# A change to a kernel

A Trainium2 kernel in raw Bass. Each change is traced through the code before it is run; then its result is given, and at the end why.

## The inputs

From the reference program:

~~~python
kernel_name = 'mk_perceiver_d2_seqx_r4_5ff850'
~~~

The reference program's inputs, by name, type and shape:

~~~text
x: float32 [64, 32, 256]
ctx_1024: float32 [64, 257, 256]
mask_BxSxS2_ik1: int32 [64, 32, 257]
L0_xattn_wq: float32 [256, 256]
L0_xattn_wk: float32 [256, 256]
L0_xattn_wv: float32 [256, 256]
L0_xattn_w_out: float32 [256, 256]
L0_attn_W1: float32 [256, 1536]
L0_attn_b1: float32 [1536]
L0_attn_W2: float32 [512, 256]
L0_attn_b2: float32 [256]
L0_attn_init_h: float32 [512]
L0_ffn_Wg: float32 [256, 8]
L0_ffn_W1: float32 [8, 256, 1024]
L0_ffn_b1: float32 [8, 1024]
L0_ffn_W2: float32 [8, 1024, 256]
L0_ffn_b2: float32 [8, 256]
L0_ffn_Ws1: float32 [256, 1024]
L0_ffn_bs1: float32 [1024]
L0_ffn_Ws2: float32 [1024, 256]
L0_ffn_bs2: float32 [256]
L1_xattn_wq: float32 [256, 256]
L1_xattn_bq: float32 [256]
L1_xattn_wk: float32 [256, 256]
L1_xattn_bk: float32 [256]
L1_xattn_wv: float32 [256, 256]
L1_xattn_bv: float32 [256]
L1_attn_Wq: float32 [256, 256]
L1_attn_bq: float32 [256]
L1_attn_Wk: float32 [256, 256]
L1_attn_bk: float32 [256]
L1_attn_Wv: float32 [256, 256]
L1_attn_bv: float32 [256]
L1_ffn_gate_w: float32 [16, 256]
L1_ffn_gate_bias: float32 [16]
L1_ffn_w1: float32 [16, 192, 256]
L1_ffn_w2: float32 [16, 256, 192]
L1_ffn_w3: float32 [16, 192, 256]
L1_ffn_ws1: float32 [192, 256]
L1_ffn_ws2: float32 [256, 192]
L1_ffn_ws3: float32 [192, 256]
~~~

## The kernel

This version passes the check below. Parts that the changes do not touch are left out, as marked.

~~~python
from contextlib import ExitStack
import numpy as np
import concourse.bass as bass
from concourse import mybir
F32 = mybir.dt.float32
BF16 = mybir.dt.bfloat16
F16 = mybir.dt.float16
I32 = mybir.dt.int32
U32 = mybir.dt.uint32
ALU = mybir.AluOpType
ACT = mybir.ActivationFunctionType
AX = mybir.AxisListType
P = 128
B, S, D = 64, 32, 256
SK = 257
T = B * S
# ... lines 17 to 33 left out
class Count:
    def __init__(self, sem, credit=0, unit=1):
        self.sem, self.credit, self.unit, self.base = sem, credit, unit, 0
    def at(self, n):
        return (n + self.credit + self.base) * self.unit
    def next(self):
        self.base += 1
# ... lines 41 to 49 left out
    def count(self, name, credit=0, unit=1):
        self.counts.append(Count(self.ctx.enter_context(self.nc.semaphore(name)), credit, unit))
        return self.counts[-1]
def group(g):
    return bass.ds(g * TG, TG)
# ... lines 55 to 57 left out
CONST = {"ident": P, "pair": 2 * S, "repeat": 2 * S, "causal": P, "iota": P, "earlier": 16, "before": P, "token": NT, "spare": SLOT_TILES, "sequence": P // S}
def const_table():
# ... lines 60 to 62 left out
    parts = {
# ... lines 64 to 70 left out
        "token": 1 + p + P * np.arange(NT)[None, :],
# ... lines 72 to 74 left out
    return np.concatenate([np.asarray(parts[n], np.float32) for n in CONST], axis=1)
# ... lines 76 to 102 left out
class Boundary:
    def __init__(self, weights, produce=None, project=None, take=None, fetch=None, prepare=None, rows=False, units=0):
        self.plain, self.split = weights
        self.produce, self.project, self.take = produce, project, take
        self.fetch, self.prepare, self.rows, self.units = fetch, prepare, rows, units
def boundary(k, b):
# ... lines 109 to 113 left out
    with ExitStack() as ctx, nc.Block() as block:
# ... lines 115 to 131 left out
        def _(sp):
# ... lines 133 to 138 left out
            if b.rows:
                for t in range(NT):
                    sp.wait_ge(k.l_low.sem, k.l_low.at(t + 1))
                    sp.dma_start(k.n_rows[t * P:(t + 1) * P, :], row[t % 4][:, :, :].rearrange("p x d -> p (x d)")).then_inc(k.l_rows[t % 4].sem, 16)
# ... lines 143 to 179 left out
        def _(act):
# ... lines 181 to 187 left out
            def high(t):
                act.wait_ge(k.l_normed.sem, k.l_normed.at(t + 1))
                act.wait_ge(k.l_turn.sem, k.l_turn.at(t - 3))
                if b.rows and t >= 4:
# ... lines 192 to 272 left out
    for s, n in ((k.l_added, H if b.produce else 0), (k.l_made, H if b.produce else 0), (k.l_stats, NT), (k.l_varied, H), (k.l_std, H), (k.l_inv, H), (k.l_normed, NT), (k.l_high, NT),
                 (k.l_low, NT), (k.l_turn, NT), (k.l_turned, NT), (k.split_loaded, len(b.split)), (k.split_high, len(pieces)), (k.split_done, len(pieces)), (k.plain_loaded, len(b.plain))):
        s.base += n
    if b.rows:
        for q in range(4):
            k.l_rows[q].base += NT // 4
    k.projected.base += G * b.units
    k.p_taken.base += G * b.units
# ... lines 281 to 306 left out
def heads_attention(k, stage):
# ... lines 308 to 329 left out
    with ExitStack() as ctx:
# ... lines 331 to 350 left out
        with nc.Block() as block:
            @block.sync
            def _(sp):
                def fetch(i, p):
                    b = 2 * i + p
                    sp.wait_ge(k.a_centred.sem, k.a_centred.at(b - 1))
                    sp.dma_start(ctx_t[p][:, :, :], k.dram["ctx_t"][bass.ds(b, 1), :, :].rearrange("o (c p) n -> p (o c) n", p=P)).then_inc(k.a_ctx[p].sem, 16)
                    sp.wait_ge(k.a_maskb.sem, k.a_maskb.at(b - 1))
                    for r in range(4):
                        sp.dma_start(mask_i[p][r * S:(r + 1) * S, :], k.dram["mask"][bass.ds(b, 1), :, :].rearrange("o s n -> (o s) n")).then_inc(k.a_mask[p].sem, 16)
# ... lines 361 to 364 left out
            def _(pe):
# ... lines 366 to 387 left out
                def scores(i, p):
# ... lines 389 to 391 left out
                    for c in range(C):
                        for r in range(4):
                            rows = slice(r * S, (r + 1) * S)
                            pe.matmul(ps[c * 64:(c + 1) * 64, SB + r, 0:SK], k.repeat_bf[rows, :], mask_b[p][rows, :], start=True, stop=False)
                    pe.wait_ge(k.a_kcopied.sem, k.a_kcopied.at(b + 1))
                    pe.wait_ge(k.a_qblk.sem, k.a_qblk.at(b + 1))
                    for c in range(C):
                        for r in range(4):
                            rows = slice(r * S, (r + 1) * S)
                            last = pe.matmul(ps[c * 64:(c + 1) * 64, SB + r, 0:SK], q_blk[p][rows, c, :], k_t[p][rows, c, :], start=False, stop=True)
# ... lines 402 to 502 left out
            def _(pool):
                def queries_and_mask(i, p):
# ... lines 505 to 507 left out
                    q = q_t[:, :, bass.ds(b * S, S)].unsqueeze(2).broadcast_to([P, C, 2, S])
# ... lines 509 to 526 left out
            def _(dve):
# ... lines 528 to 557 left out
                def own(i, p):
# ... lines 559 to 561 left out
                    dve.scalar_tensor_tensor(o_half[:, :, :], both[:, :, 0, :], pair[:, 0:1], v_last[:, :, bass.ds(b, 1)].broadcast_to([P, C, S]), ALU.mult, ALU.add).then_inc(k.a_osum.sem, 1)
                    dve.wait_ge(k.a_osum.sem, k.a_osum.at(b + 1))
                    dve.scalar_tensor_tensor(o_t[:, :, bass.ds(b * S, S)], both[:, :, 1, :], pair[:, S:S + 1], o_half[:, :, :], ALU.mult, ALU.add).then_inc(k.a_own.sem, 1)
# ... lines 565 to 708 left out
class Mixture:
    def __init__(self, n, experts, chosen, blocks, width, shared_weight):
        self.n, self.E, self.K, self.blocks, self.width, self.shared_weight = n, experts, chosen, blocks, width, shared_weight
        self.tiles = T * chosen // P + experts - 1
# ... lines 713 to 717 left out
class Routing:
    def __init__(self, k, mix, ctx):
        self.w = k.sb("r_w", [P, mix.K, NT], ctx=ctx)
        self.choice = k.sb("r_choice", [P, NT, 8], ctx=ctx)
        self.token = k.sb("r_token", [P, mix.tiles], I32, ctx=ctx)
        self.dest = k.sb("r_dest", [P, mix.tiles], I32, ctx=ctx)
        self.expert = k.sb("r_expert", [P, mix.tiles], I32, ctx=ctx)
def route(k, mix, wg, wh, wl, scores, choose, r):
    nc, ps, c_ = k.nc, k.ps, k.c
    E, K, NTL = mix.E, mix.K, mix.tiles
    LB, PB, SB = 7, 6, 5
    with ExitStack() as ctx, nc.Block() as block:
# ... lines 730 to 790 left out
        def _(dve):
# ... lines 792 to 852 left out
            for kk in range(K):
                for t in range(NT):
                    u = kk * NT + t
                    dve.wait_ge(k.m_placed.sem, k.m_placed.at(u - 3))
                    dve.tensor_scalar(hot_lo[u % 4][:, :], iota_h[:, :], lo_f[:, kk, t:t + 1], c_["token"][:, t:t + 1], ALU.is_equal, ALU.mult)
# ... lines 858 to 865 left out
            dve.tensor_scalar(r.token[:, :], row_f[:, 0, :], 1.0, 0.0, ALU.subtract, ALU.max).then_inc(k.m_chain.sem, 1)
# ... lines 867 to 870 left out
    for s, n in ((k.m_logits, 1), (k.m_counted, 1),
                 (k.m_prefixed, 1), (k.m_onehot, NT * K), (k.m_placed, NT * K), (k.m_shift, 1), (k.m_expd, 1), (k.t_cast, mix.blocks),
                 (k.t_wlow, mix.blocks), (k.t_raw[0], (mix.blocks + 1) // 2), (k.t_raw[1], mix.blocks // 2)):
        s.base += n
# ... lines 875 to 877 left out
class Experts:
    def __init__(self, k, eng, mix, r, tiles):
        self.k, self.eng, self.mix, self.r, self.tiles = k, eng, mix, r, tiles
        self.known = {}
    def of(self, s):
        if self.r is None:
            return self.mix.E
        if s not in self.known:
            n = min(AT_ONCE, self.tiles - s)
# ... lines 887 to 891 left out
def first_tiles(k, mix, wh, wl, b1, r=None):
    nc, ps = k.nc, k.ps
    shared = r is None
    N = NT if shared else mix.tiles
# ... lines 896 to 898 left out
    with ExitStack() as ctx, nc.Block() as block:
# ... lines 900 to 904 left out
        else:
            y = [k.sb(f"{name}_y{p}", [P, D], ctx=ctx) for p in range(2)]
            rows = [k.sb(f"rows{b}", [P, 2 * D], F16, ctx=ctx) for b in range(4)]
# ... lines 908 to 913 left out
        def _(pe):
            experts = Experts(k, pe, mix, r, N)
            def turn(s):
                pe.wait_ge(k.t_rows[s % 4].sem, k.t_rows[s % 4].at(s // 4 + 1))
                pe.wait_ge(k.t_xcopied.sem, k.t_xcopied.at(s - 1))
                out = ps[:, XB + s % 2, 0:D].bitcast(F16)
                for x in range(2 * C):
                    last = pe.transpose(out[:, x * P:(x + 1) * P], rows[s % 4][:, x * P:(x + 1) * P], k.ident_h[:, :])
                last.then_inc(k.t_trans.sem, 1)
# ... lines 923 to 964 left out
        def _(act):
            experts = Experts(k, act, mix, r, N)
            def silu(s):
                e = experts.of(s)
                for f in range(FC):
# ... lines 970 to 973 left out
                    last = act.activation(h32[n][:, at:at + P], ps[:, UB + 2 * (s % 2) + n, at:at + P], ACT.Silu, scale=1 / (WS * NS), bias=b1[:, bass.ds(e * FC + f, 1)])
# ... lines 975 to 988 left out
                else:
                    act.wait_ge(k.t_down.sem, k.t_down.at(s + 1))
                    if s >= 2:
                        act.wait_ge(k.t_stored[s % 2].sem, k.t_stored[s % 2].at(s // 2))
                    act.activation(y[s % 2][:, :], ps[:, YB + s % 2, 0:D], ACT.Copy, scale=1 / (WS * HS)).then_inc(k.t_ycopied.sem, 1)
        @block.vector
        def _(dve):
            def take(s):
                dve.wait_ge(k.t_trans.sem, k.t_trans.at(s + 1))
                dve.wait_ge(k.t_up.sem, k.t_up.at(2 * (s - 1)))
                dve.tensor_copy(x_s[s % 2][:, :, :, :].rearrange("p x c n -> p (x c n)"), ps[:, XB + s % 2, 0:D].bitcast(F16)).then_inc(k.t_xcopied.sem, 1)
            def split(s):
                dve.wait_ge(k.t_down.sem, k.t_down.at(s - 1))
                for n in range(2):
                    piece = slice(n * HALF, (n + 1) * HALF)
                    h, high, low = h32[n][:, :], hs[s % 2][0][:, piece], hs[s % 2][1][:, piece]
                    dve.wait_ge(k.t_act.sem, k.t_act.at(2 * s + n + 1))
                    dve.tensor_scalar(high, h, HS, None, ALU.mult).then_inc(k.t_high.sem, 1)
                    dve.wait_ge(k.t_high.sem, k.t_high.at(2 * s + n + 1))
                    dve.scalar_tensor_tensor(low, h, HS, high, ALU.mult, ALU.subtract).then_inc(k.t_low.sem, 1)
            def add(s):
                dve.wait_ge(k.t_down.sem, k.t_down.at(s + 1))
                dve.scalar_tensor_tensor(k.x[:, s, :], ps[:, YB + s % 2, 0:D], mix.shared_weight / (WS * HS), k.x[:, s, :], ALU.mult, ALU.add).then_inc(k.t_ycopied.sem, 1)
            def cast_low(q):
                dve.wait_ge(k.t_cast.sem, k.t_cast.at(q + 1))
                dve.scalar_tensor_tensor(wl[:, q, :], raw[q % 2][:, :], WS, wh[:, q, :], ALU.mult, ALU.subtract).then_inc(k.t_wlow.sem, 1)
            if not shared:
                take(0)
                take(1)
                take(2)
            split(0)
            split(1)
            for s in range(N):
                if not shared and s + 3 < N:
                    take(s + 3)
                if s + 2 < N:
                    split(s + 2)
                if shared:
                    add(s)
                    for q in range(s * F, (s + 1) * F):
                        cast_low(q)
        @block.sync
        def _(sp):
            if shared:
                for q in range(N * F):
                    sp.wait_ge(k.t_wlow.sem, k.t_wlow.at(q - 1))
                    sp.dma_start(raw[q % 2][:, :], k.dram[f"m{mix.n}_w"][q, :, :]).then_inc(k.t_raw[q % 2].sem, 16)
        @block.gpsimd
        def _(pool):
            def gather(s):
                pool.wait_ge(k.t_trans.sem, k.t_trans.at(s - 3))
                pool.indirect_dma_start(rows[s % 4][:, :], None, k.n_rows, bass.IndirectOffsetOnAxis(ap=r.token[:, s:s + 1], axis=0)).then_inc(k.t_rows[s % 4].sem, 16)
            def scatter(s):
                pool.wait_ge(k.t_ycopied.sem, k.t_ycopied.at(s + 1))
                pool.indirect_dma_start(k.y_rows, bass.IndirectOffsetOnAxis(ap=r.dest[:, s:s + 1], axis=0), y[s % 2][:, :], None).then_inc(k.t_stored[s % 2].sem, 16)
            if not shared:
                for s in range(4):
                    gather(s)
                for s in range(N):
                    if s + 4 < N:
                        gather(s + 4)
                    scatter(s)
                for p in range(2):
                    pool.wait_ge(k.t_stored[p].sem, k.t_stored[p].at((N + 1 - p) // 2))
    for s in (k.t_down, k.t_ycopied):
        s.base += N
    for s in (k.t_up, k.t_act, k.t_high, k.t_low):
        s.base += 2 * N
    if shared:
        for s in (k.t_cast, k.t_wlow):
            s.base += N * F
        for p in range(2):
            k.t_raw[p].base += N * F // 2
    else:
        for s in (k.t_trans, k.t_xcopied):
            s.base += N
        for p in range(2):
            k.t_stored[p].base += (N + 1 - p) // 2
        for b in range(4):
            k.t_rows[b].base += (N + 3 - b) // 4
# ... lines 1069 to 1075 stand in the diff
    with ExitStack() as ctx, nc.Block() as block:
        h32 = [k.sb(f"h{b}", [P, 2, P], ctx=ctx) for b in range(4)]
        hs = [k.sb(f"hs{b}", [P, 3, P], F16, ctx=ctx) for b in range(4)]
        raw = [k.sb(f"raw{b}", [P, mix.width], ctx=ctx) for b in range(4)]
# ... lines 1080 to 1085 stand in the diff
            return tuple(x_s[u % 4][:, x, :, :] for x in range(2))
        def casts(u):
            return range(2 * u, 2 * u + 2) if u < 2 else range(u + 2, u + 3) if u + 2 < mix.E else ()
        @block.tensor
        def _(pe):
            shared, routed = Experts(k, pe, mix, None, NT), Experts(k, pe, mix, r, mix.tiles)
            def expert(u):
# ... lines 1093 to 1099 stand in the diff
                    last = pe.transpose(out[:, x * P:(x + 1) * P], rows[s % R][:, x * P:(x + 1) * P], k.ident_h[:, :])
                last.then_inc(k.t_trans.sem, 1)
            def ascend(u, j):
                e, x = expert(u), source(u)
                if j == 0:
                    if u >= NT:
                        pe.wait_ge(k.t_xcopied.sem, k.t_xcopied.at(u - NT + 1))
                    if u == NT:
                        pe.wait_ge(k.t_wlow.sem, k.t_wlow.at(mix.E))
                    pe.wait_ge(k.t_low.sem, k.t_low.at(u - 3))
                products = [(w, a, c) for w, a in three((wh, wl), x) for c in range(C)]
                for n, (w, a, c) in enumerate(products):
                    last = pe.matmul(ps[:, UB + u % 4, j * P:(j + 1) * P], at_block(w, e, c * UP + j * P, P), a[:, c, :], start=(n == 0), stop=(n == len(products) - 1))
                if j == 2:
                    last.then_inc(k.t_up.sem, 1)
            def descend(u, j):
                e, out, h = expert(u), ps[:, YB + u % 2, 0:D], hs[u % 4]
                if j == 0:
                    pe.wait_ge(k.t_low.sem, k.t_low.at(u + 1))
                    if u < NT + 2:
                        pe.wait_ge(k.t_added.sem, k.t_added.at(u - 1))
                    else:
                        pe.wait_ge(k.t_ycopied.sem, k.t_ycopied.at(u - NT - 1))
                    pe.matmul(out, h[:, 0, :], at_block(wh, e, DOWN, D), start=True, stop=False)
                    pe.matmul(out, h[:, 1, :], at_block(wh, e, DOWN, D), start=False, stop=False)
                elif j == 1:
                    pe.matmul(out, h[:, 2, :], at_block(wh, e, DOWN + D, D), start=False, stop=False)
                    pe.matmul(out, h[:, 0, :], at_block(wl, e, DOWN, D), start=False, stop=False)
                else:
                    pe.matmul(out, h[0:REST, 2, :], at_block(wl[0:REST, :, :], e, DOWN + D, D), start=False, stop=True).then_inc(k.t_down.sem, 1)
                    routed.done(u - NT)
            for u in range(2):
                for j in range(3):
                    ascend(u, j)
            for u in range(N):
                if NT <= u + 3 < N:
                    turn(u + 3)
                for j in range(3):
                    if u + 2 < N:
                        ascend(u + 2, j)
                    descend(u, j)
        @block.scalar
        def _(act):
            def take(u):
                s = u - NT
                act.wait_ge(k.t_trans.sem, k.t_trans.at(s + 1))
                act.wait_ge(k.t_up.sem, k.t_up.at(u - 3))
                act.activation(x_s[u % 4][:, :, :, :].rearrange("p x c n -> p (x c n)"), ps[:, XB + s % 2, 0:D].bitcast(F16), ACT.Copy).then_inc(k.t_xcopied.sem, 1)
            def silu(u):
                act.wait_ge(k.t_up.sem, k.t_up.at(u + 1))
                act.wait_ge(k.t_low.sem, k.t_low.at(u - 3))
                act.activation(h32[u % 4][:, :, :].rearrange("p j n -> p (j n)"), ps[:, UB + u % 4, 0:2 * P], ACT.Silu, scale=1 / (WS * NS)).then_inc(k.t_act.sem, 1)
            def cast(e):
                act.wait_ge(k.t_raw[e % 4].sem, k.t_raw[e % 4].at(e // 4 + 1))
                act.activation(wh[:, e, :], raw[e % 4][:, :], ACT.Copy, scale=WS).then_inc(k.t_cast.sem, 1)
            def result(u):
                s = u - NT
                act.wait_ge(k.t_down.sem, k.t_down.at(u + 1))
                if s >= 4:
                    act.wait_ge(k.t_stored[s % 4].sem, k.t_stored[s % 4].at(s // 4))
                act.activation(y[s % 4][:, :], ps[:, YB + u % 2, 0:D], ACT.Copy, scale=1 / (WS * HS)).then_inc(k.t_ycopied.sem, 1)
            silu(0)
            silu(1)
            for u in range(N):
                if NT <= u + 3 < N:
                    take(u + 3)
                if u + 2 < N:
                    silu(u + 2)
                for e in casts(u):
                    cast(e)
                if u >= NT:
                    result(u)
        @block.vector
        def _(dve):
            def gate(u):
                h, z = h32[u % 4], hs[u % 4]
                dve.wait_ge(k.t_down.sem, k.t_down.at(u - 3))
                dve.wait_ge(k.t_act.sem, k.t_act.at(u + 1))
                dve.scalar_tensor_tensor(h[:, 0, :], ps[:, UB + u % 4, 2 * P:3 * P], HS / (WS * NS), h[:, 0, :], ALU.mult, ALU.mult)
                dve.scalar_tensor_tensor(h[0:REST, 1, :], ps[REST:P, UB + u % 4, P:2 * P], HS / (WS * NS), h[0:REST, 1, :], ALU.mult, ALU.mult).then_inc(k.t_gated.sem, 1)
                dve.wait_ge(k.t_gated.sem, k.t_gated.at(u + 1))
                dve.tensor_copy(z[:, 0, :], h[:, 0, :])
                dve.tensor_copy(z[0:REST, 2, :], h[0:REST, 1, :]).then_inc(k.t_high.sem, 1)
                dve.wait_ge(k.t_high.sem, k.t_high.at(u + 1))
                dve.tensor_tensor(z[:, 1, :], h[:, 0, :], z[:, 0, :], ALU.subtract)
                dve.tensor_tensor(z[REST:P, 2, :], h[0:REST, 1, :], z[0:REST, 2, :], ALU.subtract).then_inc(k.t_low.sem, 1)
            def add(u):
                dve.wait_ge(k.t_down.sem, k.t_down.at(u + 1))
                dve.scalar_tensor_tensor(k.x[:, u, :], ps[:, YB + u % 2, 0:D], mix.shared_weight / (WS * HS), k.x[:, u, :], ALU.mult, ALU.add).then_inc(k.t_added.sem, 1)
            def cast_low(e):
                dve.wait_ge(k.t_cast.sem, k.t_cast.at(e + 1))
                dve.scalar_tensor_tensor(wl[:, e, :], raw[e % 4][:, :], WS, wh[:, e, :], ALU.mult, ALU.subtract).then_inc(k.t_wlow.sem, 1)
            gate(0)
            gate(1)
            for u in range(N):
                if u + 2 < N:
                    gate(u + 2)
                if u < NT:
                    add(u)
                for e in casts(u):
                    cast_low(e)
        @block.sync
        def _(sp):
            for e in range(mix.E):
                sp.wait_ge(k.t_wlow.sem, k.t_wlow.at(e - 3))
                sp.dma_start(raw[e % 4][:, :], k.dram[f"m{mix.n}_w"][e, :, :]).then_inc(k.t_raw[e % 4].sem, 16)
        @block.gpsimd
# ... lines 1207 to 1221 stand in the diff
    for s in (k.t_up, k.t_act, k.t_gated, k.t_high, k.t_low, k.t_down):
        s.base += N
    k.t_added.base += NT
    for s in (k.t_cast, k.t_wlow):
        s.base += mix.E
    for s in (k.t_trans, k.t_xcopied, k.t_ycopied):
        s.base += mix.tiles
# ... lines 1229 to 1236 stand in the diff
    CB = 4
    with ExitStack() as ctx, nc.Block() as block:
        y = [k.sb(f"c_y{p}", [P, K, D], ctx=ctx) for p in range(4)]
        if biases is not None:
            cw_t = k.sb("cw_t", [E + 1, T], ctx=ctx)
            hot = k.sb("cw_hot", [P, K, NT, E], ctx=ctx)
            cw = k.sb("cw", [P, NT, E + 1], ctx=ctx)
        @block.sync
        def _(sp):
            chosen = k.y_rows[0:K * T, :].rearrange("(k t p) d -> t p k d", k=K, p=P)
            def store(t):
                sp.wait_ge(k.g_added.sem, k.g_added.at(t + 1))
                sp.dma_start(out[t * P:(t + 1) * P, :], k.x[:, t, :]).then_inc(k.out_stored.sem, 16)
            for t in range(NT):
                sp.wait_ge(k.g_added.sem, k.g_added.at(t - 3))
                sp.dma_start(y[t % 4][:, :, :], chosen[t]).then_inc(k.g_load[t % 4].sem, 16)
                if out is not None and t >= 4:
                    store(t - 4)
            if fetch is not None:
                fetch(sp)
            if out is not None:
                for t in range(NT - 4, NT):
                    store(t)
                sp.wait_ge(k.out_stored.sem, k.out_stored.at(NT))
        if biases is not None:
            @block.tensor
            def _(pe):
                pe.wait_ge(k.m_cw.sem, k.m_cw.at(1))
                for t in range(NT):
                    last = pe.transpose(ps[0:E + 1, t // 4, (t % 4) * P:(t % 4 + 1) * P], cw[:, t, :], c_["ident"])
                last.then_inc(k.m_cwt.sem, 1)
                pe.wait_ge(k.g_weights.sem, k.g_weights.at(1))
                for s in range(NT // 2):
                    pe.wait_ge(k.g_based.sem, k.g_based.at(s - 3))
                    for t in (2 * s, 2 * s + 1):
                        last = pe.matmul(ps[:, CB + s % 4, t % 2 * D:(t % 2 + 1) * D], cw_t[:, t * P:(t + 1) * P], biases[:, :], start=True, stop=True)
                    last.then_inc(k.g_biased.sem, 1)
        @block.vector
        def _(dve):
            if biases is not None:
                dve.memset(cw[:, :, E:E + 1], mix.shared_weight)
                for n in range(K):
                    last = dve.tensor_tensor(hot[:, n, :, :], c_["iota"][:, 0:E].unsqueeze(1).broadcast_to([P, NT, E]), r.choice[:, :, n:n + 1].broadcast_to([P, NT, E]), ALU.is_equal)
                last.then_inc(k.m_chain.sem, 1)
                dve.wait_ge(k.m_chain.sem, k.m_chain.next())
                for n in range(K):
                    last = dve.tensor_tensor(hot[:, n, :, :], hot[:, n, :, :], r.w[:, n, :].unsqueeze(2).broadcast_to([P, NT, E]), ALU.mult)
                last.then_inc(k.m_chain.sem, 1)
                dve.wait_ge(k.m_chain.sem, k.m_chain.next())
                dve.tensor_tensor(cw[:, :, 0:E], hot[:, 0, :, :], hot[:, 1, :, :], ALU.add).then_inc(k.m_cw.sem, 1)
                dve.wait_ge(k.m_cwt.sem, k.m_cwt.at(1))
                dve.tensor_copy(cw_t[:, :].rearrange("e (g n) -> e g n", g=G), ps[0:E + 1, 0:G, :]).then_inc(k.g_weights.sem, 1)
            for t in range(0, NT, 2):
                pair = (t, t + 1)
                if biases is not None:
                    both = k.x[:, t:t + 2, :].rearrange("p t d -> p (t d)")
                    dve.wait_ge(k.g_biased.sem, k.g_biased.at(t // 2 + 1))
                    dve.tensor_tensor(both, both, ps[:, CB + t // 2 % 4, :], ALU.add).then_inc(k.g_based.sem, 1)
                    dve.wait_ge(k.g_based.sem, k.g_based.at(t // 2 + 1))
                for n in range(K):
                    for q in pair:
                        if n == 0:
                            dve.wait_ge(k.g_load[q % 4].sem, k.g_load[q % 4].at(q // 4 + 1))
                        else:
                            dve.wait_ge(k.g_part.sem, k.g_part.at((K - 1) * t + 2 * n - 1 + (q - t)))
                        last = dve.scalar_tensor_tensor(k.x[:, q, :], y[q % 4][:, n, :], r.w[:, n, q:q + 1], k.x[:, q, :], ALU.mult, ALU.add)
                        last.then_inc((k.g_part if n < K - 1 else k.g_added).sem, 1)
    k.g_added.base += NT
    k.g_part.base += (K - 1) * NT
    if biases is not None:
        for s, n in ((k.m_cw, 1), (k.m_cwt, 1), (k.g_weights, 1), (k.g_biased, NT // 2), (k.g_based, NT // 2)):
            s.base += n
    for p in range(4):
        k.g_load[p].base += NT // 4
def at_block(w, q, lo, n):
    size = 2 * w.shape[2]
    octets = w[:, :, :].rearrange("p q n -> p (q n)").bitcast(mybir.dt.uint8)
    return octets[:, bass.ds(q * size + 2 * lo, 2 * n)].bitcast(F16)
def stage_first_mixture_and_attentions(k):
    nc, ps = k.nc, k.ps
    mix = MIX0
    with ExitStack() as stage:
# ... lines 1319 to 1322 left out
        boundary(k, Boundary(weights, rows=True))
# ... lines 1324 to 1363 left out
class Ring:
    SLOTS = 5
    def __init__(self, k, ctx):
        self.k = k
        self.turned = k.sb("b_ctx_t", [P, self.SLOTS, QB, C, SK], ctx=ctx)
        self.rows = k.sb("b_ctx", [P, self.SLOTS, QB, 2, D], ctx=ctx)
# ... lines 1370 to 1373 left out
    def fetch_rows(self, eng, n):
        k, a = self.k, n % self.SLOTS
        rows = k.dram["ctx"][n * QB:(n + 1) * QB, :, :]
        for r in range(2):
            eng.dma_start(self.rows[:, a, :, r, :], rows[:, r * P:(r + 1) * P, :].rearrange("j p d -> p j d")).then_inc(k.b_ctx[a].sem, 16)
        eng.dma_start(self.last[:, a, :], rows[:, 2 * P:SK, :].rearrange("j o d -> j (o d)")).then_inc(k.b_ctx[a].sem, 16)
QB = 4
# ... lines 1381 to 1398 left out
def single_attention(k, stage, qp_t, ring, combine_with):
# ... lines 1400 to 1439 left out
    with ExitStack() as ctx:
# ... lines 1441 to 1452 left out
        with nc.Block() as block:
# ... lines 1454 to 1465 left out
            def _(pe):
# ... lines 1467 to 1483 left out
                def weigh(n):
# ... lines 1485 to 1489 left out
                    for r in range(2):
                        for j in range(QB):
                            last = pe.matmul(ps[j * S:(j + 1) * S, OB + p, 0:D], p_t[p][:, r, j * S:(j + 1) * S], ring.rows[:, a, j, r, :],
# ... lines 1493 to 1681 left out
def stage_second_mixture(k):
    nc, ps = k.nc, k.ps
    mix = MIX1
    with ExitStack() as stage:
        r = Routing(k, mix, stage)
        weights = stage_weights(k, stage, ["L1_ffn_gate_bias"], ["L1_ffn_gate_w_t"])
        boundary(k, Boundary(weights, rows=True))
# ... lines 1689 to 1692 left out
        combine(k, mix, r, out=k.dram["out"])
# ... lines 1694 to 1763 left out
def build(nc, dram):
    with ExitStack() as ctx:
# ... lines 1766 to 1769 left out
        k.n_h, k.n_l = k.n[:, 0, :, :], k.n[:, 1, :, :]
        k.consts = k.sb("consts_sb", [P, sum(CONST.values())])
        k.c, at = {}, 0
        for name, n in CONST.items():
            k.c[name] = k.consts[:, at:at + n]
            at += n
        k.ones_row = k.sb("ones_row", [1, SK])
        k.ones_h = k.sb("ones_h", [P, P], F16)
        k.eps = k.sb("eps", [P, 1])
        k.ident_h = k.sb("ident_h", [P, P], F16)
        k.before_h = k.sb("before_h", [P, P], F16)
        k.ident_bf = k.sb("ident_bf", [P, P], BF16)
        k.repeat_bf = k.sb("repeat_bf", [P, 2 * S], BF16)
        k.causal_bf = k.sb("causal_bf", [P, P], BF16)
        k.w = {}
        k.entered = 0
        k.n_rows = nc.dram_tensor("n_rows", [T, 2 * D], F16, kind="Internal").ap()
        k.y_rows = nc.dram_tensor("y_rows", [K1 * T + SLOT_TILES * P, D], F32, kind="Internal").ap()
        k.l_made = k.count("l_made")
        k.l_added = k.count("l_added", 2)
        k.l_stats = k.count("l_stats")
        k.l_varied = k.count("l_varied")
        k.l_std = k.count("l_std")
        k.l_inv = k.count("l_inv")
        k.l_normed = k.count("l_normed")
        k.l_high = k.count("l_high")
        k.l_low = k.count("l_low")
        k.l_turn = k.count("l_turn", 4)
        k.l_turned = k.count("l_turned", 2)
        k.split_high = k.count("split_high")
        k.split_done = k.count("split_done")
        k.projected = k.count("projected")
        k.p_taken = k.count("p_taken", 4)
        k.ident_ready = k.count("ident_ready")
        k.r_biased = k.count("r_biased")
        k.c_biased = k.count("c_biased")
        k.g_weights = k.count("g_weights")
        k.g_biased = k.count("g_biased")
        k.g_based = k.count("g_based", 4)
        k.a_keys_done = k.count("a_keys_done", 2)
        k.a_kproj = k.count("a_kproj")
        k.a_kcopied = k.count("a_kcopied", 1)
        k.a_vcopied = k.count("a_vcopied", 1)
        k.a_qblk = k.count("a_qblk")
        k.a_maskb = k.count("a_maskb", 2)
        k.a_ptcopied = k.count("a_ptcopied", 2)
        k.a_scored = k.count("a_scored", 2)
        k.a_normed = k.count("a_normed", 2)
        k.a_pt = k.count("a_pt", 4)
        k.a_own = k.count("a_own", 2)
        k.a_out = k.count("a_out", 2)
        k.a_max = k.count("a_max")
        k.a_exp = k.count("a_exp", 4)
        k.a_inv = k.count("a_inv")
        k.a_centred = k.count("a_centred", 2)
        k.a_high = k.count("a_high")
        k.a_low = k.count("a_low", 2)
        k.a_osum = k.count("a_osum")
        k.a_vlast = k.count("a_vlast")
        k.a_vtaken = k.count("a_vtaken")
        k.a_split = k.count("a_split")
        k.r_proj = k.count("r_proj")
        k.r_added = k.count("r_added", 1)
        k.r_scan = k.count("r_scan", 2)
        k.r_out = k.count("r_out", 1)
        k.r_init = k.count("r_init")
        k.r_valued = k.count("r_valued")
        k.r_sig = k.count("r_sig", 2)
        k.r_floor = k.count("r_floor")
        k.r_sum = k.count("r_sum")
        k.r_inv = k.count("r_inv")
        k.r_gates = k.count("r_gates")
        k.r_first = k.count("r_first")
        k.m_chain = k.count("m_chain")
        k.m_logits = k.count("m_logits")
        k.m_counted = k.count("m_counted")
        k.m_prefixed = k.count("m_prefixed")
        k.m_onehot = k.count("m_onehot", 2)
        k.m_placed = k.count("m_placed", 4)
        k.m_shift = k.count("m_shift")
# ... lines 1850 to 1856 stand in the diff
        k.t_high = k.count("t_high", 2)
        k.t_low = k.count("t_low", 4)
        k.t_down = k.count("t_down", 4)
        k.t_ycopied = k.count("t_ycopied", 2)
        k.t_added = k.count("t_added", 2)
        k.t_cast = k.count("t_cast", 2)
        k.t_wlow = k.count("t_wlow", 4)
        k.t_gated = k.count("t_gated")
        k.g_added = k.count("g_added", 8)
        k.g_part = k.count("g_part")
        k.b_scored = k.count("b_scored", 4)
        k.b_out = k.count("b_out", 4)
        k.b_exp = k.count("b_exp", 3)
        k.b_normed = k.count("b_normed", 3)
        k.b_tcopied = k.count("b_tcopied", 2)
        k.b_trans = k.count("b_trans", 2)
        k.b_taken = k.count("b_taken", 2)
        k.b_ocopied = k.count("b_ocopied", 2)
        k.b_oturned = k.count("b_oturned", 2)
        k.b_max = k.count("b_max")
        k.b_inv = k.count("b_inv")
        k.c_valued = k.count("c_valued")
        k.c_top = k.count("c_top")
        k.c_scored = k.count("c_scored")
        k.c_vcopied = k.count("c_vcopied", 2)
        k.c_exp = k.count("c_exp", 3)
        k.c_normed = k.count("c_normed", 3)
        k.c_tcopied = k.count("c_tcopied", 2)
        k.c_trans = k.count("c_trans", 3)
        k.c_taken = k.count("c_taken", 2)
        k.c_out = k.count("c_out", 4)
        k.c_max = k.count("c_max")
        k.c_inv = k.count("c_inv")
        k.consts_loaded = k.count("consts_loaded", unit=16)
        k.plain_loaded = k.count("plain_loaded", unit=16)
        k.split_loaded = k.count("split_loaded", unit=16)
        k.out_stored = k.count("out_stored", unit=16)
        k.a_last = k.count("a_last", unit=16)
        k.m_bias = k.count("m_bias", unit=16)
        k.a_ctx = [k.count(f"a_ctx{p}", unit=16) for p in range(2)]
        k.a_mask = [k.count(f"a_mask{p}", unit=16) for p in range(2)]
        k.t_raw = [k.count(f"t_raw{p}", unit=16) for p in range(4)]
        k.l_rows = [k.count(f"l_rows{p}", unit=16) for p in range(4)]
        k.b_ctx_t = [k.count(f"b_ctx_t{p}", unit=16) for p in range(Ring.SLOTS)]
        k.b_ctx = [k.count(f"b_ctx{p}", unit=16) for p in range(Ring.SLOTS)]
        k.g_load = [k.count(f"g_load{p}", unit=16) for p in range(4)]
        k.t_rows = [k.count(f"t_rows{p}", unit=16) for p in range(8)]
        k.t_stored = [k.count(f"t_stored{p}", unit=16) for p in range(4)]
        k.x_loaded = [k.count(f"x_loaded{g}", unit=16) for g in range(G)]
        start(k)
        stages = [stage_heads_and_recurrence, stage_first_mixture_and_attentions, stage_second_mixture]
        for s in STAGES:
            k.stage = stages[s].__name__
            k.first = s == STAGES[0]
            stages[s](k)
def columns(a):
    return np.ascontiguousarray(a.reshape(-1, P).T)
def lay_out(i):
    T_ = np.transpose
    a = {
        "x": i["x"].reshape(T, D), "consts": const_table(),
        "ctx_t": T_(i["ctx_1024"], (0, 2, 1)), "ctx_last_t": i["ctx_1024"][:, SK - 1, :].T, "ctx": i["ctx_1024"], "mask": i["mask_BxSxS2_ik1"],
        "L0_xattn_wq_t": i["L0_xattn_wq"].T, "L0_xattn_wk_t": i["L0_xattn_wk"].T, "L0_xattn_wv_t": i["L0_xattn_wv"].T,
        "L0_xattn_wout_t": i["L0_xattn_w_out"].T,
        "L0_attn_W1": i["L0_attn_W1"], "L0_attn_W2": i["L0_attn_W2"], "L0_ffn_Wg": i["L0_ffn_Wg"],
        "L1_xattn_wq": i["L1_xattn_wq"], "L1_xattn_wk_t": i["L1_xattn_wk"].T, "L1_xattn_wv": i["L1_xattn_wv"],
        "L1_attn_Wq_t": i["L1_attn_Wq"].T, "L1_attn_Wk_t": i["L1_attn_Wk"].T, "L1_attn_Wv_t": i["L1_attn_Wv"].T,
        "L1_ffn_gate_w_t": i["L1_ffn_gate_w"].T,
        "L1_ffn_gate_bias": np.broadcast_to(i["L1_ffn_gate_bias"][None, :], (P, E1)),
    }
    for n in ["L0_attn_b1", "L0_attn_init_h", "L1_xattn_bq", "L1_xattn_bk", "L1_attn_bq", "L1_attn_bk"]:
        a[n] = columns(i[n])
    for n in ["L0_attn_b2", "L1_xattn_bv", "L1_attn_bv"]:
        a[n] = np.broadcast_to(i[n][None, :], (P, D))
    w1 = np.concatenate([i["L0_ffn_W1"], i["L0_ffn_Ws1"][None]]).reshape(E0 + 1, C, P, F0)
    w2 = np.concatenate([i["L0_ffn_W2"], i["L0_ffn_Ws2"][None]]).reshape(E0 + 1, 2, F0 // P // 2, P, D)
    w2 = T_(w2, (0, 1, 3, 2, 4)).reshape(E0 + 1, 2, P, F0)
    a["m0_w"] = np.concatenate([w1, w2], axis=1).reshape(-1, P, F0)
    a["m0_b1"] = columns(np.concatenate([i["L0_ffn_b1"], i["L0_ffn_bs1"][None]]))
    a["m0_b2"] = np.concatenate([i["L0_ffn_b2"], i["L0_ffn_bs2"][None]])
    gate, up, down = (np.concatenate([i[f"L1_ffn_{n}"], i[f"L1_ffn_{m}"][None]]) for n, m in (("w1", "ws1"), ("w3", "ws3"), ("w2", "ws2")))
    gate, up, down = (T_(w, (0, 2, 1)) for w in (gate, up, down))
    ascent = np.concatenate([gate[:, :, 0:P], gate[:, :, P:I1], up[:, :, P:I1], up[:, :, 0:P]], axis=2)
    ascent = T_(ascent.reshape(E1 + 1, C, P, 3 * P), (0, 2, 1, 3)).reshape(E1 + 1, P, C * 3 * P)
    rest = down[:, P:I1, :]
    a["m1_w"] = np.concatenate([ascent, down[:, 0:P, :], np.concatenate([rest, rest], axis=1)], axis=2)
    return {n: np.ascontiguousarray(v) for n, v in a.items()}
def kernel(**inputs):
# ... lines 1945 to 1948 left out
    dram = {n: nc.dram_tensor(f"in_{n}", a.shape, mybir.dt.from_np(a.dtype), kind="ExternalInput").ap() for n, a in arrays.items()}
    dram["out"] = nc.dram_tensor("out_0_dram", [T, D], F32, kind="ExternalOutput").ap()
# ... lines 1951 to 1953 left out
~~~

## The check

Each version is built for the chip and then run in the instruction-level simulator with its race detector on. The run must end, and the outputs must be finite and agree with the reference within bounds. A version can fail by a data race, a semaphore race, a deadlock, NaN or inf, wrong values, a read of memory that it has not written, or a refusal by the build. The simulator fills memory that was never written with NaN and refuses most reads of bytes that still belong to an earlier tile. The race detector takes semaphore waits and drains, with what follows from them, as order. Queue order serves between TensorE's matmuls and transposes, except in the row-tile case below; on another engine it does not order a compute instruction's write after an earlier compute instruction's read, whatever the distance. It also counts as data races, when nothing orders them, two engines on one PSUM bank and 32-partition quadrant, reads included; two matmuls from different row tiles of one tiling mode into one bank and quadrant; and two Pool instructions in which different Q7 cores both read or both write the same 16 partitions, the cores being counted from each operand's start partition. A wait on an engine's compute instruction covers its earlier compute instructions. Most reads of SBUF or PSUM bytes last written under another tensor's name are refused, padding included.

## Change 1, to the kernel above

~~~diff
--- before.py
+++ after.py
@@ -1069,7 +1069,7 @@
 def second_tiles(k, mix, wh, wl, r):
     nc, ps = k.nc, k.ps
     N = NT + mix.tiles
-    R = 8
+    R = 32
     UB, YB, XB = 0, 4, 6
     UP, DOWN = 3 * P, C * 3 * P
     REST = I1 - P
@@ -1080,6 +1080,8 @@
         y = [k.sb(f"y{b}", [P, D], ctx=ctx) for b in range(4)]
         rows = [k.sb(f"rows{b}", [P, 2 * D], F16, ctx=ctx) for b in range(R)]
         x_s = [k.sb(f"x_s{b}", [P, 2, C, P], F16, ctx=ctx) for b in range(4)]
+        def loads(batch):
+            return sum(min(4, mix.tiles - 4 * n) for n in range(batch % 8, batch + 1, 8))
         def source(u):
             if u < NT:
                 return tuple(n[:, :, u * P:(u + 1) * P] for n in (k.n_h, k.n_l))
@@ -1093,7 +1095,7 @@
                 return shared.of(u) if u < NT else routed.of(u - NT)
             def turn(u):
                 s = u - NT
-                pe.wait_ge(k.t_rows[s % R].sem, k.t_rows[s % R].at(s // R + 1))
+                pe.wait_ge(k.t_rows[s // 4 % 8].sem, k.t_rows[s // 4 % 8].at(loads(s // 4)))
                 pe.wait_ge(k.t_xcopied.sem, k.t_xcopied.at(s - 1))
                 out = ps[:, XB + s % 2, 0:D].bitcast(F16)
                 for x in range(2 * C):
@@ -1207,15 +1209,15 @@
         def _(pool):
             def gather(s):
                 pool.wait_ge(k.t_trans.sem, k.t_trans.at(s - R + 1))
-                pool.indirect_dma_start(rows[s % R][:, :], None, k.n_rows, bass.IndirectOffsetOnAxis(ap=r.token[:, s:s + 1], axis=0)).then_inc(k.t_rows[s % R].sem, 16)
+                pool.indirect_dma_start(rows[s % R][:, :], None, k.n_rows, bass.IndirectOffsetOnAxis(ap=r.token[:, s:s + 1], axis=0)).then_inc(k.t_rows[s // 4 % 8].sem, 16)
             def scatter(s):
                 pool.wait_ge(k.t_ycopied.sem, k.t_ycopied.at(s + 1))
                 pool.indirect_dma_start(k.y_rows, bass.IndirectOffsetOnAxis(ap=r.dest[:, s:s + 1], axis=0), y[s % 4][:, :], None).then_inc(k.t_stored[s % 4].sem, 16)
-            for s in range(R - 2):
-                gather(s)
+            gathered = 0
             for s in range(mix.tiles):
-                if s + R - 2 < mix.tiles:
-                    gather(s + R - 2)
+                while gathered < min(R - 4 + (mix.tiles - R + 4) * (s + 1) // mix.tiles, mix.tiles):
+                    gather(gathered)
+                    gathered += 1
                 scatter(s)
             for b in range(4):
                 pool.wait_ge(k.t_stored[b].sem, k.t_stored[b].at((mix.tiles + 3 - b) // 4))
@@ -1229,8 +1231,8 @@
     for b in range(4):
         k.t_raw[b].base += mix.E // 4
         k.t_stored[b].base += (mix.tiles + 3 - b) // 4
-    for b in range(R):
-        k.t_rows[b].base += (mix.tiles + R - 1 - b) // R
+    for s in range(mix.tiles):
+        k.t_rows[s // 4 % 8].base += 1
 def combine(k, mix, r, biases=None, fetch=None, out=None):
     nc, ps, c_ = k.nc, k.ps, k.c
     E, K = mix.E, mix.K
@@ -1850,7 +1852,7 @@
         k.m_expd = k.count("m_expd")
         k.m_cw = k.count("m_cw")
         k.m_cwt = k.count("m_cwt")
-        k.t_trans = k.count("t_trans", 8)
+        k.t_trans = k.count("t_trans", 32)
         k.t_xcopied = k.count("t_xcopied", 2)
         k.t_up = k.count("t_up", 4)
         k.t_act = k.count("t_act")
~~~

### Trace

1. The hunks, in order.
 - `R = 8` to `R = 32`: the ring `rows{b}`, [P, 512] F16, grows from 8 to 32 tiles.
 - New `loads(batch)`: host arithmetic, a count of gathers.
 - `turn`: waits on `t_rows[s // 4 % 8]` at `loads(s // 4)` instead of one semaphore per slot.
 - `gather`/Pool loop: increments `t_rows[s // 4 % 8]`; the prologue of gathers goes and a paced `while` replaces the one-per-trip refill.
 - Base update: one per tile on `t_rows[s // 4 % 8]`.
 - `t_trans` credit from 8 to 32.

2. Ring size. Each `rows` tile is 512 x 2 = 1024 bytes per partition, so 32 KiB against 8 KiB, a growth of 24 KiB. Neighbours visible: `k.x` 16 KiB, `n_h`/`n_l` 16 KiB, `raw` 4 x 1280 x 4 = 20 KiB, `h32` 4 KiB, `hs` 3 KiB, `y` 4 KiB, `x_s` 4 KiB. `wh` and `wl` take 5120 bytes per expert block, and E1 is in a left-out line, so no exact total can be formed. With 9 blocks they take 45 KiB, and the listed tensors reach about 144 KiB, well below the 208 KiB or so usable that the Trainium skill's SBUF page gives. Nothing printed shows an overflow.

3. Slot reuse. Does `gather(32)` overwrite slot 0 while `turn(0)` reads it? `pool.wait_ge(k.t_trans.sem, k.t_trans.at(s - R + 1))` for s = 32 asks `at(1)`, the completion of `turn(0)`, whose last transpose increments `t_trans`. For s = 0 the argument is -31, and the credit 32 makes it 1 + base, already covered by the credit. `first_tiles` asks `at(s - 3)`, at least 29 + base there. The WAR is closed by that wait.

4. Shared counter. Four gathers now increment one semaphore. The Trainium skill's DMA page warns that two DMAs in flight on one semaphore can let a partial threshold pass before the earlier one has landed. `turn` for s = 0 waits `at(loads(0))` = 4 + base, times 16, the sum of all four gathers of the batch, so no mixture of partial counts can meet it. Batch 8 returns to `t_rows[0]`: can its increments meet the wait of batch 0? `gather(32)` waits for `turn(0)`, which already waited for all 64 increments of batch 0. The waits of `turn(1)` to `turn(3)` ask a value already reached. No early pass arises.

5. `loads` and bases. With M = `mix.tiles` = 39 as a worked number, batch 9 holds tiles 36, 37, 38: `loads(9)` = min(4, 35) + min(4, 3), from n = 1 and n = 9, = 7. The base hunk adds to `t_rows[1]` one for s = 4..7 and 36..38, which is 7. They agree.

6. M itself. `self.tiles = T * chosen // P + experts - 1` gives 16 K + E - 1. K1 and E1 stand in left-out lines. With K = 2 it is at least 32 + E - 1; E divisible by 4 (from `mix.E // 4`) gives 35 and up, and 39 for E = 8. The pacing `mix.tiles - R + 4` is a positive growth only for M above 28. For M = 23 (K = 1, E = 8) the first trip's target is 28 - 1 = 27, cut to M, so everything is gathered at once. A 32-slot ring makes little sense in that case.

7. The Pool loop with M = 39. The target before `scatter(s)` is 28 + 11 (s + 1) // 39.
 - s = 0: 28, tiles 0..27 issued.
 - s = 20: 28 + 231 // 39 = 33.
 - s = 29: 28 + 330 // 39 = 36, tiles up to 35.
 - s = 33: 28 + 374 // 39 = 37, tiles up to 36.
 - s = 35: 38. s = 38: 39, only on the last trip.

8. What must be issued before `scatter(s)` can proceed? It waits `t_ycopied.at(s + 1)`, from `result(NT + s)`, which waits `t_down.at(u + 1)` from `descend(u)`. In the PE loop `turn(u + 3)` stands before `descend(u)`, so the PE must pass `turn` of tile s + 3 first. That `turn` now needs the whole batch (s + 3) // 4, not only its own tile.
 - s = 25: `turn(28)`, batch 7, 32 tiles needed; 28 + 286 // 39 = 35 issued. Closed.
 - s = 29: `turn(32)`, batch 8, 36 needed; 36 issued. Closed exactly.
 - s = 33: `turn(36)`, batch 9, 39 needed; 37 issued. Not closed.

9. Following s = 33. The PE reaches u = NT + 33 and waits `t_rows[1]` at 7 x 16 above base. It has received 4 + 1 = 5 gathers, since only tile 36 of batch 9 has gone. `gather(37)` stands in the Pool's trip s = 35 and `gather(38)` in trip s = 38, both behind `scatter(33)`. `scatter(33)` waits for `t_ycopied` 34, which needs `descend(NT + 33)`, behind the blocked PE wait. Act waits in `result(NT + 33)` for the same matmul. No other engine issues these gathers. The ring is closed: PE on Pool, Pool on Act, Act on PE.

10. Does it depend on M = 39? For any M above 28, (M - 28)(s + 1) // M equals M - 28 only at s + 1 = M. The first tile f of the last batch is turned before `descend(NT + f - 3)`, and it needs all M gathers before `scatter(f - 3)`, with f - 3 below M - 1. At least one gather is missing there, so every M above 28 stalls. Only M up to 28 escapes.

11. Remaining places. The indirect gather keeps its operand shapes and its engine; `k.n_rows` is still written by `boundary` with `rows=True`. The final `t_stored` waits are unchanged but are never reached.

12. Weighing. Slot reuse, counting and bases close. The slow pacing against the whole-batch wait does not: the last batch is required before its last gather can be issued. This holds on every schedule for M above 28, which K of 2 or more gives. The remaining doubt is the unseen MIX1 and the SBUF total. The forecast is a deadlock near the end of the routed tiles.

Verdict before the run: it deadlocks (chance of passing: 6 in 100).

### Result

The version deadlocked.

~~~text
DeadlockException: Deadlock detected!
simulate(): machine quiescent with 11 timeline(s) still parked — deadlock:
  Core 0: ACT waits for PE, PE waits for PL, PL waits for ACT.
  The program has branches, so an instruction said to be still to come may never run.
  Core 0: ACT is stuck at I-28087 (EventSemaphore, just before kernel.py:1149): t_trans (Sem165) is 139 and must be >= 140. PE I-26529 (Matmult, kernel.py:1102) would add 1, but comes 4 instructions after I-26525, where PE is stuck; 10 more instructions would add to it.
  Core 0: PE is stuck at I-26525 (EventSemaphore, just before kernel.py:1102): t_rows1 (Sem235) is 320 and must be >= 352. PL I-29796 (DMACopy, kernel.py:1212) would add 16, but comes 3 instructions after I-29791, where PL is stuck; 1 more instruction would add to it.
  Core 0: PL is stuck at I-29791 (RegisterMove, just before kernel.py:1215): t_ycopied (Sem172) is 122 and must be >= 123. ACT I-28094 (Activation, kernel.py:1162) would add 1, but comes 5 instructions after 
~~~

## Trying a fix

Step 10 found this fault. PE's `t_rows1` wait for 352 is `turn(68)`; 320 leaves two gathers of batch 17 missing, behind `scatter(65)`, where PL waits for `t_ycopied` 123. With the wait of `turn` and its place in the PE loop kept, a repair must issue the whole batch of tile s + 3 before `scatter(s)`; the pacing line decides that.

~~~diff
--- before.py
+++ after.py
@@ -1216,5 +1216,5 @@
             gathered = 0
             for s in range(mix.tiles):
-                while gathered < min(R - 4 + (mix.tiles - R + 4) * (s + 1) // mix.tiles, mix.tiles):
+                while gathered < min(max(R - 4 + (mix.tiles - R + 4) * (s + 1) // mix.tiles, (s + 3) // 4 * 4 + 4), mix.tiles):
                     gather(gathered)
                     gathered += 1
~~~

The floor `(s + 3) // 4 * 4 + 4` covers the batch that `turn` of tile s + 3 needs, so before `scatter(65)` 72 tiles are issued. It is at most s + 7, so an added gather waits only for a `turn` at least 26 tiles before s, already reachable. Counts, bases and space stay as they were. The remaining risk is a race that the deadlock hid; the shared counters appear ordered through `t_trans`. Chance of passing: 91 in 100.

The patched version passed the check.

The run confirms that the floor closes the wait cycle and that no race hidden behind it shows; the patched version was not run on a chip. The patch cures the fault. It gives up some of the even pacing: with 79 routed tiles, as the message's 11 `t_trans` increments still to come from tile 68 on give, the floor first exceeds the paced target before `scatter(65)`, so most of the gathers from tile 70 on are issued earlier. The shared counters and the ring of 32 stay; neither was tested alone.

## Why change 1 failed

An engine's queue holds its later instructions behind an unmet wait, so every gather that `scatter(s)` depends on through other engines has to be issued before it. The PE loop, where `turn(u + 3)` precedes `descend(u)`, sets that distance. Before the change each `turn` needed its own tile's gather alone, and `gather(s + R - 2)`, with R = 8, ran six tiles ahead of `scatter(s)`. The same semaphore cycle would hang a chip.

The trace in hindsight. Steps 8 and 10 decided it: PE needs the whole batch before the scatter that stands in front of that batch's last gathers. Step 9 is false in "Act waits in `result(NT + 33)` for the same matmul": `take(u + 3)` comes first in the ACT loop, so ACT waits in `take` on `t_trans`, as the message shows. Step 12's "the last batch is required before its last gather can be issued" is true for 79 tiles as well, but the first stall then comes before the last batch, at batch 17, of 0 to 19. Step 6 and the M = 39 runs rested on left-out constants, marked as a worked number; step 10's argument holds for 79 too. The SBUF doubt of step 2 is settled: the version was built and ran.

To carry over. When a per-tile wait becomes a per-batch wait, check that the producer's loop has issued the whole batch before the first step that depends, through other engines, on that batch's first tile; run the pacing formula at the step that first needs each batch, here s = f - 3 for a batch whose first tile is f.
